# A change to a kernel

A Trainium2 kernel in raw Bass. Each change is traced through the code before it is run; then its result is given, and at the end why.

## The inputs

From the reference program:

~~~python
kernel_name = 'mk_conv_attn_hybrid_d2_conv_nchw512_r4_e19f9f'
~~~

The reference program's inputs, by name, type and shape:

~~~text
x: float32 [16, 128, 16, 16]
L0_conv_Wq: float32 [128, 128, 3, 3]
L0_conv_Wk: float32 [128, 128, 3, 3]
L0_conv_Wv: float32 [128, 128, 3, 3]
L0_conv_Wc: float32 [128, 128, 3, 3]
L0_conv_gamma: float32 [128]
L0_conv_beta: float32 [128]
L1_attn_wq_s: float32 [128, 128]
L1_attn_wk_s: float32 [128, 128]
L1_attn_wv_r: float32 [128, 32]
L1_attn_wq_r: float32 [128, 128]
L1_attn_wk_ret: float32 [16, 16]
L1_attn_w_out: float32 [128, 128]
L1_ffn_Wg: float32 [128, 8]
L1_ffn_W1: float32 [8, 128, 512]
L1_ffn_W2: float32 [8, 512, 128]
~~~

## The kernel

This version passes the check below. Parts that the changes do not touch are left out, as marked.

~~~python
from contextlib import ExitStack
import concourse.bass as bass
from concourse import mybir
F32 = mybir.dt.float32
F32R = mybir.dt.float32r
I32 = mybir.dt.int32
U32 = mybir.dt.uint32
ALU = mybir.AluOpType
ACT = mybir.ActivationFunctionType
AX = mybir.AxisListType
P = 128
NI, HW = 16, 16
PIX = HW * HW
TOK = NI * PIX
PAD = HW + 2
CH = 512
NCH = TOK // CH
G = CH // P
TAPS = [(dy, dx) for dy in range(3) for dx in range(3)]
NEG = -1.0e30
EPS = 1e-5
def f32(ap):
    return ap.bitcast(F32)
def need(eng, semaphore, count):
    if not isinstance(count, int) or count > 0:
        eng.wait_ge(semaphore, count)
# ... lines 27 to 40 left out
        scores = sb("scores", [P, G, P], where=ctx)
# ... lines 42 to 134 left out
            def exponent(c):
                act.wait_ge(shifted, c + 1)
                need(act, probs_ready, c)
                nc.scalar.activation(expd[:, :, :], scores[:, :, :], ACT.Exp, scale=scale).then_inc(a_exp, 1)
# ... lines 139 to 238 left out
            def turn(c):
                pe.wait_ge(probs_ready, c + 1)
                need(pe, probs_t_ready, c)
                for g in range(G):
                    last = pe.transpose(ps_pt[:, g * P:(g + 1) * P], probs[:, g, :], ident[:, :])
                last.then_inc(probs_turned, 1)
# ... lines 245 to 270 left out
def image_norm(nc, sb, sem, bank, pad_h, pad_l, virt, gamma, beta, ones, norm_a, norm_b):
    with ExitStack() as ctx:
# ... lines 273 to 291 left out
        def _(sp):
            sp.dma_start(gb[:, 0:1], gamma).then_inc(gb_loaded, 16)
            sp.dma_start(gb[:, 1:2], beta).then_inc(gb_loaded, 16)
# ... lines 295 to 306 left out
        def _(dve):
# ... lines 308 to 320 left out
            dve.wait_ge(var_summed, 2)
            nc.vector.tensor_scalar(var[:, :], bank[1][:, 0:NI], EPS, None, ALU.add).then_inc(b_steps, 1)
            dve.wait_ge(rstd_done, 1)
            dve.wait_ge(gb_loaded, 32)
            nc.vector.tensor_scalar(norm_a[:, :], norm_a[:, :], gb[:, 0:1], None, ALU.mult).then_inc(b_steps, 1)
            dve.wait_ge(b_steps, 5)
            nc.vector.tensor_tensor(off[:, :], mu[:, :], norm_a[:, :], ALU.mult).then_inc(b_steps, 1)
            dve.wait_ge(b_steps, 6)
            nc.vector.tensor_scalar(norm_b[:, :], off[:, :], -1.0, gb[:, 1:2], ALU.mult, ALU.add).then_inc(b_steps, 1)
        @block.tensor
        def _(pe):
            pe.wait_ge(b_consts, 2)
            pe.wait_ge(chan_done, NI)
            pe.matmul(bank[0][:, 0:NI], ones[:, :], chan[:, :, 0], start=True, stop=True).then_inc(mean_summed, 1)
            pe.wait_ge(var_summed, 1)
            pe.matmul(bank[1][:, 0:NI], ones[:, :], off[:, :], start=True, stop=True).then_inc(var_summed, 1)
def token_attention(nc, sb, sem, bank, pad_h, pad_l, resid, virt, z2_h, z2_l, logits, ident, wc_h, wc_l, norm_a,
                    norm_b, d_wqs, d_wks, d_wvr, d_wqrT, d_wkretT, d_wout, d_wg):
    S, D = 8, 16
    NP = S // 2
    NR = 160
    RV = 34
    RVW = 96
    with ExitStack() as ctx:
# ... lines 345 to 362 left out
        q_l = sb("q_l", [P, CH], F32R, ctx)
        k_h = sb("k_h", [P, CH], F32R, ctx)
        k_l = sb("k_l", [P, CH], F32R, ctx)
        q_stack = sb("q_stack", [P, NP, CH], F32R, ctx)
        k_stack = sb("k_stack", [P, S, CH], F32R, ctx)
        one_rows = sb("one_rows", [P, 2, CH], where=ctx)
        rvx = sb("rvx", [P, G, RVW], where=ctx)
        r_query = virt[:, :].rearrange("p n h w -> p (n h w)").rearrange("p (g j f) -> p g j f", j=G, f=P)
        s_max = sb("s_max", [P, 2, S], where=ctx)
        m_split = sb("m_split", [P, 2, S, 2], F32R, ctx)
        m_rows = sb("m_rows", [2 * S, PIX], F32R, ctx)
        expd = sb("s_expd", [P, 2, 2, PIX], where=ctx)
        ret = sb("ret", [P, 2, S, 2, RV], where=ctx)
        prod = sb("prod", [P, 2, S, D], where=ctx)
        sim = sb("sim", [P, 2, S], where=ctx)
        r_inv = sb("r_inv", [P, 2, S], where=ctx)
        r_gate = sb("r_gate", [P, 2, S], where=ctx)
        o_tok = sb("o_tok", [P, G, P], where=ctx)
        o_t = sb("o_t", [P, CH], where=ctx)
        ln_stats = sb("ln_stats", [P, G, 6], where=ctx)
        ln_mv = sb("ln_mv", [P, G, 2], where=ctx)
        ln_var = sb("ln_var", [P, G], where=ctx)
# ... lines 385 to 393 left out
        ones_steps = sem("ones_steps")
        stack_init = sem("stack_init")
# ... lines 396 to 413 left out
        q_ready = sem("q_ready")
        k_ready = sem("k_ready")
        tok_done = sem("tok_done")
        tok_copied = sem("tok_copied")
        stacked = [sem("stacked0"), sem("stacked1")]
        s_done = sem("s_done")
        max_done = sem("max_done")
        m_steps = sem("m_steps")
        m_turned = sem("m_turned")
        m_ready = sem("m_ready")
        m_moved = sem("m_moved")
        st_done = sem("st_done")
        exp_done = sem("exp_done")
        pv_done = sem("pv_done")
# ... lines 428 to 438 left out
        z2_ready = sem("z2_ready")
        routed = sem("routed")
        logits_kept = sem("logits_kept")
        t2_chunk, z2_tok, z2_f = sb("t2_chunk", [P, CH], where=ctx), sb("z2_tok", [P, G, P], where=ctx), \
            sb("z2_f", [P, CH], where=ctx)
        img_h = pad_h[:, :].rearrange("p (n h w) -> p n h w", n=NI, h=PAD)
        img_l = pad_l[:, :].rearrange("p (n h w) -> p n h w", n=NI, h=PAD)
        ps_conv, ps_s, ps_st, ps_pv, ps_x = bank[0], bank[1:3], bank[3:5], bank[5:7], bank[7]
        WLOADS = 6
        STACK = 16 * (3 * NP + 3 * S)
        RS, LS = 10, 3
        block = ctx.enter_context(nc.Block())
        def chunk(tensor, g):
            return tensor[:, bass.ds(g * CH, CH)]
        @block.sync
        def _(sp):
            for dst, src in ((wq, d_wqs), (wk, d_wks), (wvr, d_wvr), (wqr_t, d_wqrT), (wout, d_wout), (wg, d_wg)):
                sp.dma_start(dst[:, :], src).then_inc(a_loaded, 16)
            sp.wait_ge(blocks_zeroed, 1)
            for s in range(S):
                at = slice(s * D, (s + 1) * D)
                sp.dma_start(ret_blocks[at, at], d_wkretT).then_inc(blocks_loaded, 16)
            def stack(g, b):
                tok = slice(b * PIX, (b + 1) * PIX)
                if b == 0:
                    sp.wait_ge(q_ready, g + 1)
                else:
                    need(sp, st_done, 2 * S * g)
                for p in range(NP):
                    for slot, part in enumerate((q_h, q_l, q_h)):
                        sp.dma_start(f32(q_stack[32 * slot:32 * slot + 32, p, tok]), f32(part[32 * p:32 * p + 32, tok])
                                     ).then_inc(stacked[b], 16)
                if b == 0:
                    sp.wait_ge(k_ready, g + 1)
                for s in range(S):
                    for slot, part in enumerate((k_h, k_h, k_l)):
                        row = 32 * slot + D * (s % 2)
                        sp.dma_start(f32(k_stack[row:row + D, s, tok]), f32(part[D * s:D * s + D, tok])
                                     ).then_inc(stacked[b], 16)
            def move_max(g, b):
                sp.wait_ge(m_ready, 2 * g + b + 1)
                for p in range(NP):
                    sp.dma_start(f32(q_stack[96:100, p, b * PIX:(b + 1) * PIX]), f32(m_rows[4 * p:4 * p + 4, :])
                                 ).then_inc(m_moved, 16)
            def body(g, last=False):
                move_max(g, 0)
                move_max(g, 1)
                if not last:
                    stack(g + 1, 0)
                    stack(g + 1, 1)
            sp.wait_ge(stack_init, NP + 1)
            stack(0, 0)
            stack(0, 1)
            body(0)
            with sp.Fori(1, NCH - 1) as g:
                body(g)
            body(NCH - 1, last=True)
        @block.gpsimd
        def _(pool):
            pool.memset(ret_blocks[:, :], 0.0).then_inc(blocks_zeroed, 1)
            pool.memset(power[:, :], -0.5).then_inc(c_consts, 1)
            pool.memset(rvx[:, :, 2 * D:RVW], 1.0).then_inc(c_consts, 1)
            pool.memset(f32(k_stack[:, :, :]), 0.0).then_inc(stack_init, 1)
            pool.wait_ge(blocks_zeroed, 1)
            pool.wait_ge(c_consts, 2)
            pool.wait_ge(stack_init, 1)
            pool.memset(one_rows[96:100], 1.0).then_inc(ones_steps, 1)
            pool.wait_ge(ones_steps, 1)
            pool.affine_select(out=one_rows[96:100], in_=one_rows[96:100], compare_op=ALU.is_ge, fill=0.0, base=0,
                               pattern=[[-2, 2], [0, CH]], channel_multiplier=1).then_inc(ones_steps, 1)
            pool.wait_ge(ones_steps, 2)
            pool.affine_select(out=one_rows[96:100], in_=one_rows[96:100], compare_op=ALU.is_ge, fill=0.0, base=1,
                               pattern=[[2, 2], [0, CH]], channel_multiplier=-1).then_inc(ones_steps, 1)
            pool.wait_ge(ones_steps, 3)
            for p in range(NP):
                pool.tensor_copy(k_stack[96:100, 2 * p:2 * p + 2, :], one_rows[96:100]).then_inc(stack_init, 1)
                pool.wait_ge(stack_init, p + 2)
            def rstd(n):
                pool.wait_ge(ln_steps, LS * n + 3)
                pool.tensor_tensor(ln_rstd[:, :], ln_var[:, :], power[:, :], ALU.pow).then_inc(ln_power, 1)
# ... lines 519 to 523 left out
        def _(act):
            def normalise(n):
                nc.scalar.activation(virt[:, n], virt[:, n], ACT.Relu, scale=norm_a[:, n:n + 1],
                                     bias=norm_b[:, n:n + 1]).then_inc(y_done, 1)
            def high(n):
                act.wait_ge(y_done, n + 1)
                nc.scalar.activation(img_h[:, n, 1:1 + HW, 1:1 + HW], virt[:, n], ACT.Copy).then_inc(y_high, 1)
            for n in range(NI):
                normalise(n)
# ... lines 533 to 535 left out
            act.wait_ge(a_loaded, 16 * WLOADS)
            nc.scalar.activation(wq_h[:, :], wq[:, :], ACT.Copy, scale=float(D) ** -0.5).then_inc(wa_high, 1)
            nc.scalar.activation(wk_h[:, :], wk[:, :], ACT.Copy).then_inc(wa_high, 1)
            def keep_t(g):
                act.wait_ge(t_ready, g + 1)
                nc.scalar.activation(chunk(resid, g), t_chunk[:, :], ACT.Copy).then_inc(t_kept, 1)
            def split_zt(g):
                act.wait_ge(z_turned, g + 1)
                nc.scalar.activation(zt[:, :], ps_conv[:, :], ACT.Copy).then_inc(zt_steps, 1)
                act.wait_ge(zt_steps, 2 * g + 1)
                nc.scalar.activation(zt_h[:, :], zt[:, :], ACT.Copy).then_inc(zt_steps, 1)
            def split_qk(g):
                if not (isinstance(g, int) and g == 0):
                    for b in range(2):
                        act.wait_ge(stacked[b], STACK * g)
                act.wait_ge(q_done, g + 1)
                nc.scalar.activation(q_h[:, :], ps_x[:, :], ACT.Copy).then_inc(q_high, 1)
                act.wait_ge(k_done, g + 1)
                nc.scalar.activation(k_h[:, :], ps_conv[:, :], ACT.Copy).then_inc(k_high, 1)
            def keep_tok(g, half):
                act.wait_ge(tok_done, 2 * g + half + 1)
                need(act, pv_done, 2 * S * g)
                src = (ps_x, ps_conv)[half][:, 0:2 * NR].rearrange("p (j f) -> p j f", j=2)
                two = slice(2 * half, 2 * half + 2)
                nc.scalar.activation(r_query[:, g, two, :], src[:, :, 0:P], ACT.Copy).then_inc(tok_copied, 1)
                nc.scalar.activation(rvx[:, two, 0:2 * D], src[:, :, P:NR], ACT.Copy).then_inc(tok_copied, 1)
            def exponent(g, b, s):
                act.wait_ge(st_done, 2 * S * g + S * b + s + 1)
                need(act, pv_done, 2 * S * g + S * b + s - 1)
                nc.scalar.activation(expd[:, s % 2].rearrange("p a i -> p (a i)"), ps_st[s % 2][:, :], ACT.Exp
                                     ).then_inc(exp_done, 1)
            def keep_ret(g, b, half):
                act.wait_ge(pv_done, 2 * S * g + S * b + 4 * half + 4)
                need(act, ret_steps, RS * (2 * g + b - 1))
                nc.scalar.activation(ret[:, b, 4 * half:4 * half + 4].rearrange("p s i f -> p (s i f)"),
                                     ps_pv[half][:, 0:8 * RV], ACT.Copy).then_inc(ret_copied, 1)
            def gate(g, b):
                act.wait_ge(ret_steps, RS * (2 * g + b) + 4)
                nc.scalar.activation(r_gate[:, :, :], sim[:, :, :], ACT.Exp, scale=-1.0).then_inc(gate_exp, 1)
            def keep_o(g):
                act.wait_ge(o_turned, g + 1)
                nc.scalar.activation(o_t[:, :], ps_x[:, :], ACT.Copy).then_inc(o_t_ready, 1)
            def keep_t2(g):
                act.wait_ge(t2_ready, g + 1)
                nc.scalar.activation(chunk(resid, g), t2_chunk[:, :], ACT.Copy).then_inc(t2_kept, 1)
            def split_z2(g):
                act.wait_ge(z2_turned, g + 1)
                nc.scalar.activation(z2_f[:, :], ps_x[:, :], ACT.Copy).then_inc(z2_steps, 1)
                act.wait_ge(z2_steps, 2 * g + 1)
                nc.scalar.activation(chunk(z2_h, g), z2_f[:, :], ACT.Copy).then_inc(z2_steps, 1)
            def body(g, first=False, last=False):
                if not first:
                    gate(g - 1, 1)
                if not last:
                    keep_t(g + 1)
                for s in range(S):
                    exponent(g, 0, s)
                    if not first:
                        if s == 0:
                            keep_o(g - 1)
                        if s == 2:
                            keep_t2(g - 1)
                        if s == 5:
                            split_z2(g - 1)
                keep_ret(g, 0, 0)
                keep_ret(g, 0, 1)
                for s in range(S):
                    exponent(g, 1, s)
                    if s == 1:
                        gate(g, 0)
                    if not last and s == 2:
                        split_zt(g + 1)
                    if not last and s == 4:
                        split_qk(g + 1)
                    if s == 5:
                        keep_ret(g, 1, 0)
                keep_ret(g, 1, 1)
                if not last:
                    keep_tok(g + 1, 0)
                    keep_tok(g + 1, 1)
# ... lines 616 to 618 left out
            split_qk(0)
            keep_tok(0, 0)
            keep_tok(0, 1)
            body(0, first=True)
            with act.Fori(1, NCH - 1) as g:
                body(g)
            body(NCH - 1, last=True)
            gate(NCH - 1, 1)
            keep_o(NCH - 1)
            keep_t2(NCH - 1)
            split_z2(NCH - 1)
        @block.vector
        def _(dve):
            def low(n):
                dve.wait_ge(y_high, n + 1)
                inside = img_l[:, n, 1:1 + HW, 1:1 + HW]
# ... lines 635 to 639 left out
            nc.vector.scalar_tensor_tensor(wq_l[:, :], wq[:, :], float(D) ** -0.5, f32(wq_h[:, :]), ALU.mult,
                                           ALU.subtract).then_inc(wa_ready, 1)
            dve.wait_ge(wa_high, 2)
            nc.vector.tensor_tensor(wk_l[:, :], wk[:, :], f32(wk_h[:, :]), ALU.subtract).then_inc(wa_ready, 1)
            nc.vector.tensor_tensor(w_tok[:, P:P + D], wvr[:, 0:D], wvr[:, D:2 * D], ALU.subtract
                                    ).then_inc(w_tok_ready, 1)
# ... lines 646 to 655 left out
            def layer_norm(n, turned, count, dst):
                dve.wait_ge(turned, count)
                for j in range(G):
                    last = nc.vector.bn_stats(ln_stats[:, j, :], ps_x[:, j * P:(j + 1) * P])
                last.then_inc(ln_steps, 1)
                dve.wait_ge(ln_steps, LS * n + 1)
                nc.vector.memset(ln_var[:, :], 0.0)
                for j in range(G):
                    last = nc.vector.bn_aggr(ln_mv[:, j, :], ln_stats[:, j, :])
                last.then_inc(ln_steps, 1)
                dve.wait_ge(ln_steps, LS * n + 2)
                nc.vector.tensor_scalar(ln_var[:, :], ln_mv[:, :, 1], EPS, None, ALU.add).then_inc(ln_steps, 1)
                dve.wait_ge(ln_power, n + 1)
                for j in range(G):
                    last = nc.vector.tensor_scalar(dst[:, j, :], ps_x[:, j * P:(j + 1) * P], ln_mv[:, j, 0:1],
                                                   ln_rstd[:, j:j + 1], ALU.subtract, ALU.mult)
                last.then_inc(z_ready, 1)
            def low_zt(g):
                dve.wait_ge(zt_steps, 2 * g + 2)
                nc.vector.tensor_tensor(zt_l[:, :], zt[:, :], f32(zt_h[:, :]), ALU.subtract).then_inc(zt_ready, 1)
            def low_qk(g):
                dve.wait_ge(q_high, g + 1)
                nc.vector.tensor_tensor(q_l[:, :], ps_x[:, :], f32(q_h[:, :]), ALU.subtract).then_inc(q_ready, 1)
                dve.wait_ge(k_high, g + 1)
                nc.vector.tensor_tensor(k_l[:, :], ps_conv[:, :], f32(k_h[:, :]), ALU.subtract).then_inc(k_ready, 1)
            def row_max(g, b, s):
                dve.wait_ge(s_done, 2 * S * g + S * b + s + 1)
                nc.vector.tensor_reduce(s_max[:, :, s], ps_s[s % 2][:, :].rearrange("p (a j) -> p a j", a=2), AX.X,
                                        ALU.max).then_inc(max_done, 1)
            def split_max(g, b):
                dve.wait_ge(max_done, 2 * S * g + S * b + S)
                nc.vector.tensor_scalar(m_split[:, :, :, 0], s_max[:, :, :], -1.0, None, ALU.mult).then_inc(m_steps, 1)
                dve.wait_ge(m_steps, 2 * (2 * g + b) + 1)
                nc.vector.scalar_tensor_tensor(m_split[:, :, :, 1], s_max[:, :, :], -1.0, f32(m_split[:, :, :, 0]),
                                               ALU.mult, ALU.subtract).then_inc(m_steps, 1)
                dve.wait_ge(m_turned, 2 * g + b + 1)
                need(dve, m_moved, 16 * NP * (2 * g + b))
                nc.vector.tensor_copy(m_rows[:, :], ps_x[0:2 * S, 0:PIX]).then_inc(m_ready, 1)
            def retrieve(g, b):
                r = ret[:, b].rearrange("p s i f -> p i s f")
                diff, value1, total = r[:, :, :, 0:D], r[:, :, :, D:2 * D], r[:, :, :, 2 * D]
                query = r_query[:, g, 2 * b:2 * b + 2, :].rearrange("p i (s d) -> p i s d", s=S)
                base = RS * (2 * g + b)
                wide = [P, 2, S, D]
                need(dve, ret_steps, base)
                dve.wait_ge(ret_copied, 2 * (2 * g + b) + 2)
                nc.vector.reciprocal(r_inv[:, :, :], total).then_inc(ret_steps, 1)
                nc.vector.tensor_tensor(prod[:, :, :, :], diff, query, ALU.mult).then_inc(ret_steps, 1)
                dve.wait_ge(ret_steps, base + 2)
                nc.vector.tensor_reduce(sim[:, :, :], prod[:, :, :, :], AX.X, ALU.add).then_inc(ret_steps, 1)
                dve.wait_ge(ret_steps, base + 3)
                nc.vector.tensor_tensor(sim[:, :, :], sim[:, :, :], r_inv[:, :, :], ALU.mult).then_inc(ret_steps, 1)
                dve.wait_ge(gate_exp, 2 * g + b + 1)
                nc.vector.tensor_scalar(r_gate[:, :, :], r_gate[:, :, :], 1.0, None, ALU.add).then_inc(ret_steps, 1)
                dve.wait_ge(ret_steps, base + 5)
                nc.vector.reciprocal(r_gate[:, :, :], r_gate[:, :, :]).then_inc(ret_steps, 1)
                dve.wait_ge(ret_steps, base + 6)
                nc.vector.tensor_tensor(prod[:, :, :, :], diff, r_gate[:, :, :].unsqueeze(3).broadcast_to(wide),
                                        ALU.mult).then_inc(ret_steps, 1)
                dve.wait_ge(ret_steps, base + 7)
                nc.vector.tensor_tensor(prod[:, :, :, :], prod[:, :, :, :], value1, ALU.add).then_inc(ret_steps, 1)
                dve.wait_ge(ret_steps, base + 8)
                need(dve, o_turned, g)
                nc.vector.tensor_tensor(o_tok[:, 2 * b:2 * b + 2, :].rearrange("p i (s d) -> p i s d", s=S),
                                        prod[:, :, :, :], r_inv[:, :, :].unsqueeze(3).broadcast_to(wide),
                                        ALU.mult).then_inc(ret_steps, 2)
            def add_attention(g):
                dve.wait_ge(out_done, g + 1)
                nc.vector.tensor_tensor(t2_chunk[:, :], ps_x[:, :], chunk(resid, g), ALU.add).then_inc(t2_ready, 1)
            def low_z2(g):
                dve.wait_ge(z2_steps, 2 * g + 2)
                nc.vector.tensor_tensor(chunk(z2_l, g), z2_f[:, :], f32(chunk(z2_h, g)), ALU.subtract
                                        ).then_inc(z2_ready, 1)
            def keep_logits(g):
                dve.wait_ge(routed, g + 1)
                nc.vector.tensor_copy(logits[:, bass.ds(g * G, G), :],
                                      ps_x[:, 0:G * S].rearrange("p (j e) -> p j e", j=G)).then_inc(logits_kept, 1)
            def body(g, first=False, last=False):
                for s in range(S):
                    row_max(g, 0, s)
                    if s == 3 and not first:
                        retrieve(g - 1, 1)
                split_max(g, 0)
                for s in range(S):
                    row_max(g, 1, s)
                    if s == 0 and not last:
                        add_conv(g + 1)
                    if not first:
                        if s == 1:
                            add_attention(g - 1)
                        if s == 3:
                            layer_norm(2 * g, t2_turned, g, z2_tok)
                        if s == 6:
                            low_z2(g - 1)
                        if s == 7:
                            keep_logits(g - 1)
                split_max(g, 1)
                if not last:
                    layer_norm(1 if first else 2 * g + 1, t_turned, g + 2, z_tok)
                retrieve(g, 0)
                if not last:
                    low_zt(g + 1)
                    low_qk(g + 1)
            add_conv(0)
            layer_norm(0, t_turned, 1, z_tok)
            low_zt(0)
            low_qk(0)
            body(0, first=True)
            with dve.Fori(1, NCH - 1) as g:
                body(g)
            body(NCH - 1, last=True)
            retrieve(NCH - 1, 1)
            add_attention(NCH - 1)
            layer_norm(2 * NCH - 1, t2_turned, NCH, z2_tok)
# ... lines 770 to 772 left out
        def _(pe):
            def conv_taps(g, taps):
# ... lines 775 to 782 left out
                if taps[-1] == 8:
                    last.then_inc(conv_done, 1)
            def turn(dst, src, signal):
                for j in range(G):
                    last = pe.transpose(dst[:, j * P:(j + 1) * P], src[:, j * P:(j + 1) * P], ident[:, :])
                last.then_inc(signal, 1)
            def flat(t):
                return t[:, :, :].rearrange("p j f -> p (j f)")
            def head_turn(g):
                pe.wait_ge(t_ready, g + 1)
                turn(ps_x, t_chunk, t_turned)
            def head_turn_back(g, norm):
                pe.wait_ge(z_ready, norm)
                turn(ps_conv, flat(z_tok), z_turned)
            def head_project(g):
                pe.wait_ge(zt_ready, g + 1)
                split_product(pe, ps_x[:, :], wq_h[:, :], wq_l[:, :], zt_h[:, :], zt_l[:, :], True, True
                              ).then_inc(q_done, 1)
                split_product(pe, ps_conv[:, :], wk_h[:, :], wk_l[:, :], zt_h[:, :], zt_l[:, :], True, True
                              ).then_inc(k_done, 1)
# ... lines 803 to 807 left out
                        last = pe.matmul(ps[:, j * NR:(j + 1) * NR], zt[:, at:at + P], w_tok[:, :], start=True,
                                         stop=True)
                    last.then_inc(tok_done, 1)
            def scores(g, b, s):
                if s == 0:
                    pe.wait_ge(stacked[b], STACK * (g + 1))
                need(pe, max_done, 2 * S * g + S * b + s - 1)
                at = b * PIX
                for i in range(2):
                    last = pe.matmul(ps_s[s % 2][:, i * PIX:(i + 1) * PIX],
                                     q_stack[0:96, s // 2, at + i * P:at + (i + 1) * P],
                                     k_stack[0:96, s, at:at + PIX], start=True, stop=True)
                last.then_inc(s_done, 1)
            def turn_max(g, b, free, count):
                pe.wait_ge(m_steps, 2 * (2 * g + b) + 2)
                need(pe, free, count)
                for i in range(2):
                    src = f32(m_split[:, i].rearrange("p s t -> p (s t)"))
                    last = pe.transpose(ps_x[0:2 * S, i * P:(i + 1) * P], src, ident[:, :])
                last.then_inc(m_turned, 1)
            def shifted_scores(g, b, s):
                if s == 0:
                    pe.wait_ge(m_moved, 16 * NP * (2 * g + b + 1))
                need(pe, exp_done, 2 * S * g + S * b + s - 1)
                at = b * PIX
                for i in range(2):
                    last = pe.matmul(ps_st[s % 2][:, i * PIX:(i + 1) * PIX],
                                     k_stack[0:100, s, at + i * P:at + (i + 1) * P],
                                     q_stack[0:100, s // 2, at:at + PIX], start=True, stop=True)
                last.then_inc(st_done, 1)
            def retrieve(g, b, s):
                pe.wait_ge(exp_done, 2 * S * g + S * b + s + 1)
                if s % 4 == 0:
                    need(pe, ret_copied, 2 * (2 * g + b - 1) + s // 4 + 1)
                if s == 0 and b == 0:
                    pe.wait_ge(tok_copied, 4 * g + 4)
                for i in range(2):
                    at = ((s % 4) * 2 + i) * RV
                    for a in range(2):
                        last = pe.matmul(ps_pv[s // 4][:, at:at + RVW], expd[:, s % 2, a, i * P:(i + 1) * P],
                                         rvx[:, 2 * b + a, :], start=(a == 0), stop=(a == 1))
                last.then_inc(pv_done, 1)
            def tail_turn(g):
                pe.wait_ge(ret_steps, RS * (2 * g + 2))
                pe.wait_ge(m_ready, 2 * g + 3 if not (isinstance(g, int) and g == NCH - 1) else 2 * NCH)
                turn(ps_x, flat(o_tok), o_turned)
            def tail_out(g):
                pe.wait_ge(o_t_ready, g + 1)
                pe.matmul(ps_x[:, :], wout[:, :], o_t[:, :], start=True, stop=True).then_inc(out_done, 1)
            def tail_turn2(g):
                pe.wait_ge(t2_ready, g + 1)
                turn(ps_x, t2_chunk, t2_turned)
# ... lines 860 to 862 left out
            def tail_route(g):
                pe.wait_ge(z2_steps, 2 * g + 1)
                for j in range(G):
                    last = pe.matmul(ps_x[:, j * S:(j + 1) * S], z2_f[:, j * P:(j + 1) * P], wg[:, :], start=True,
                                     stop=True)
                last.then_inc(routed, 1)
            def body(g, first=False, last=False):
                for s in range(S):
                    scores(g, 0, s)
                    if not last:
                        conv_taps(g + 1, range(s, s + 1) if s < 7 else range(7, 9))
                turn_max(g, 0, tok_copied, 4 * g + 2)
                for s in range(S):
                    shifted_scores(g, 0, s)
                    scores(g, 1, s)
                    if s:
                        retrieve(g, 0, s - 1)
                    if not first:
                        if s == 0:
                            tail_turn(g - 1)
                        if s == 1:
                            tail_out(g - 1)
                        if s == 2:
                            tail_turn2(g - 1)
                        if s == 5:
                            tail_turn_back(g - 1, 2 * g + 1)
                        if s == 6:
                            tail_route(g - 1)
                retrieve(g, 0, S - 1)
                turn_max(g, 1, *((m_ready, 1) if first else (logits_kept, g)))
                if not last:
                    pe.wait_ge(m_ready, 2 * g + 2)
                    head_turn(g + 1)
                for s in range(S):
                    shifted_scores(g, 1, s)
                    if s:
                        retrieve(g, 1, s - 1)
                    if not last and s == 2:
                        head_turn_back(g + 1, 2 if first else 2 * g + 2)
                    if not last and s == 4:
                        head_project(g + 1)
                retrieve(g, 1, S - 1)
                if not last:
                    head_tokens(g + 1)
            pe.wait_ge(a_loaded, 16 * WLOADS)
            pe.wait_ge(blocks_loaded, 16 * S)
            pe.matmul(ps_x[:, 0:P], wqr_t[:, :], ret_blocks[:, :], start=True, stop=True).then_inc(folded, 1)
            conv_taps(0, range(9))
            pe.wait_ge(w_tok_ready, 3)
            pe.wait_ge(wa_ready, 2)
            head_turn(0)
            head_turn_back(0, 1)
            head_project(0)
            head_tokens(0)
            body(0, first=True)
            with pe.Fori(1, NCH - 1) as g:
                body(g)
            body(NCH - 1, last=True)
            tail_turn(NCH - 1)
            tail_out(NCH - 1)
            tail_turn2(NCH - 1)
            tail_turn_back(NCH - 1, 2 * NCH)
            tail_route(NCH - 1)
def experts(nc, sb, sem, bank, resid, z2_h, z2_l, logits, ident, f_w1, f_w2, out):
    E, FB = 8, 4
    NK = E * FB
    NT = NCH * G
    HR, YR = 4, 2
    with ExitStack() as ctx:
# ... lines 932 to 939 left out
        first = sb("first", [P, NT], where=ctx)
# ... lines 941 to 1014 left out
            def body(g, last=False):
                for k in range(NK):
                    silu(g, k)
                    if k == NK // 4 and not last:
                        stage_weights(g + 1)
                    if k == NK - 5 and not last:
                        high_weights(g + 1)
# ... lines 1022 to 1083 left out
            def body(g, slot, turn, last=False):
                for k in range(NK):
                    scale(g, k)
                    if k == NK - 4 and not last:
                        low_weights(g + 1)
                finish(g, slot, turn)
# ... lines 1090 to 1098 left out
        def _(pe):
# ... lines 1100 to 1129 left out
            LEAD = 3
            def body(g, last=False):
                for k in range(NK):
                    if k + LEAD < NK:
                        if (k + LEAD) % FB == 0:
                            spread_weight(g, (k + LEAD) // FB)
                        up(g, k + LEAD)
                    elif not last:
                        if k + LEAD == NK:
                            spread_weight(g + 1, 0)
                        up(g + 1, k + LEAD - NK)
                    down(g, k)
                    if k == NK // 2 and not last:
                        turn_weights(g + 1)
# ... lines 1144 to 1153 left out
def mixed_kernel(nc, x_chwn, x_cnhw, w_qkv, w_c, gamma, beta, wqs, wks, wvr, wqrT, wkretT, wout, wg, f_w1, f_w2, out):
    with ExitStack() as ctx:
        def sb(name, shape, dt=F32, where=ctx):
            return where.enter_context(nc.sbuf_tensor(name, shape, dt))
        def sem(name):
            return ctx.enter_context(nc.semaphore(name))
        bank = [ctx.enter_context(nc.psum_tensor(f"bank{i}", [P, CH], F32)) for i in range(8)]
# ... lines 1161 to 1163 left out
        ident = sb("ident", [P, P])
# ... lines 1165 to 1179 left out
_INS = ["x_chwn", "x_cnhw", "w_qkv", "w_c", "gamma", "beta", "wqs", "wks", "wvr", "wqrT", "wkretT", "wout", "wg",
        "w1", "w2"]
def kernel(x, L0_conv_Wq, L0_conv_Wk, L0_conv_Wv, L0_conv_Wc, L0_conv_gamma, L0_conv_beta, L1_attn_wq_s,
# ... lines 1183 to 1191 left out
        np.stack([taps(w) for w in (L0_conv_Wq, L0_conv_Wk, L0_conv_Wv)], axis=1), taps(L0_conv_Wc),
# ... lines 1193 to 1199 left out
    for name, a in zip(_INS, laid):
        arrays[f"in_{name}"] = np.ascontiguousarray(a)
        args.append(nc.dram_tensor(f"in_{name}", a.shape, mybir.dt.from_np(a.dtype), kind="ExternalInput").ap())
    args.append(nc.dram_tensor("out", (P, TOK), F32, kind="ExternalOutput").ap())
# ... lines 1204 to 1207 left out
~~~

## The check

Each version is built for the chip and then run in the instruction-level simulator with its race detector on. The run must end, and the outputs must be finite and agree with the reference within bounds. A version can fail by a data race, a semaphore race, a deadlock, NaN or inf, wrong values, a read of memory that it has not written, or a refusal by the build. The simulator fills memory that was never written with NaN and refuses most reads of bytes that still belong to an earlier tile.

## Change 1, to the kernel above

~~~diff
--- before.py
+++ after.py
@@ -363,14 +363,14 @@
         q_l = sb("q_l", [P, CH], F32R, ctx)
         k_h = sb("k_h", [P, CH], F32R, ctx)
         k_l = sb("k_l", [P, CH], F32R, ctx)
-        q_stack = sb("q_stack", [P, NP, CH], F32R, ctx)
-        k_stack = sb("k_stack", [P, S, CH], F32R, ctx)
-        one_rows = sb("one_rows", [P, 2, CH], where=ctx)
+        q_stack = sb("q_stack", [P, 2, NP, CH], F32R, ctx)
+        k_stack = sb("k_stack", [P, 2, S, CH], F32R, ctx)
+        one_rows = sb("one_rows", [P, 2], where=ctx)
         rvx = sb("rvx", [P, G, RVW], where=ctx)
         r_query = virt[:, :].rearrange("p n h w -> p (n h w)").rearrange("p (g j f) -> p g j f", j=G, f=P)
         s_max = sb("s_max", [P, 2, S], where=ctx)
-        m_split = sb("m_split", [P, 2, S, 2], F32R, ctx)
-        m_rows = sb("m_rows", [2 * S, PIX], F32R, ctx)
+        s_neg = sb("s_neg", [P, 2, S], where=ctx)
+        m_split = sb("m_split", [P, 2, NP, 32], F32R, ctx)
         expd = sb("s_expd", [P, 2, 2, PIX], where=ctx)
         ret = sb("ret", [P, 2, S, 2, RV], where=ctx)
         prod = sb("prod", [P, 2, S, D], where=ctx)
@@ -415,13 +415,13 @@
         k_ready = sem("k_ready")
         tok_done = sem("tok_done")
         tok_copied = sem("tok_copied")
-        stacked = [sem("stacked0"), sem("stacked1")]
+        stacked = sem("stacked")
         s_done = sem("s_done")
         max_done = sem("max_done")
         m_steps = sem("m_steps")
         m_turned = sem("m_turned")
-        m_ready = sem("m_ready")
-        m_moved = sem("m_moved")
+        m_even = sem("m_even")
+        m_odd = sem("m_odd")
         st_done = sem("st_done")
         exp_done = sem("exp_done")
         pv_done = sem("pv_done")
@@ -458,61 +458,47 @@
             for s in range(S):
                 at = slice(s * D, (s + 1) * D)
                 sp.dma_start(ret_blocks[at, at], d_wkretT).then_inc(blocks_loaded, 16)
-            def stack(g, b):
-                tok = slice(b * PIX, (b + 1) * PIX)
-                if b == 0:
-                    sp.wait_ge(q_ready, g + 1)
-                else:
-                    need(sp, st_done, 2 * S * g)
+            def stack(g, ring):
+                sp.wait_ge(q_ready, g + 1)
                 for p in range(NP):
                     for slot, part in enumerate((q_h, q_l, q_h)):
-                        sp.dma_start(f32(q_stack[32 * slot:32 * slot + 32, p, tok]), f32(part[32 * p:32 * p + 32, tok])
-                                     ).then_inc(stacked[b], 16)
-                if b == 0:
-                    sp.wait_ge(k_ready, g + 1)
+                        sp.dma_start(f32(q_stack[32 * slot:32 * slot + 32, ring, p]), f32(part[32 * p:32 * p + 32, :])
+                                     ).then_inc(stacked, 16)
+                sp.wait_ge(k_ready, g + 1)
                 for s in range(S):
                     for slot, part in enumerate((k_h, k_h, k_l)):
                         row = 32 * slot + D * (s % 2)
-                        sp.dma_start(f32(k_stack[row:row + D, s, tok]), f32(part[D * s:D * s + D, tok])
-                                     ).then_inc(stacked[b], 16)
-            def move_max(g, b):
-                sp.wait_ge(m_ready, 2 * g + b + 1)
-                for p in range(NP):
-                    sp.dma_start(f32(q_stack[96:100, p, b * PIX:(b + 1) * PIX]), f32(m_rows[4 * p:4 * p + 4, :])
-                                 ).then_inc(m_moved, 16)
-            def body(g, last=False):
-                move_max(g, 0)
-                move_max(g, 1)
-                if not last:
-                    stack(g + 1, 0)
-                    stack(g + 1, 1)
-            sp.wait_ge(stack_init, NP + 1)
+                        sp.dma_start(f32(k_stack[row:row + D, ring, s]), f32(part[D * s:D * s + D, :])
+                                     ).then_inc(stacked, 16)
+            sp.wait_ge(stack_init, 2 + 2 * NP)
             stack(0, 0)
-            stack(0, 1)
-            body(0)
-            with sp.Fori(1, NCH - 1) as g:
-                body(g)
-            body(NCH - 1, last=True)
+            stack(1, 1)
+            with sp.Fori(1, NCH // 2) as pair:
+                stack(2 * pair, 0)
+                stack(2 * pair + 1, 1)
         @block.gpsimd
         def _(pool):
             pool.memset(ret_blocks[:, :], 0.0).then_inc(blocks_zeroed, 1)
             pool.memset(power[:, :], -0.5).then_inc(c_consts, 1)
             pool.memset(rvx[:, :, 2 * D:RVW], 1.0).then_inc(c_consts, 1)
-            pool.memset(f32(k_stack[:, :, :]), 0.0).then_inc(stack_init, 1)
+            pool.memset(f32(k_stack[:, :, :, :]), 0.0).then_inc(stack_init, 1)
+            pool.memset(f32(m_split[:, :, :, :]), 0.0).then_inc(stack_init, 1)
             pool.wait_ge(blocks_zeroed, 1)
             pool.wait_ge(c_consts, 2)
-            pool.wait_ge(stack_init, 1)
+            pool.wait_ge(stack_init, 2)
             pool.memset(one_rows[96:100], 1.0).then_inc(ones_steps, 1)
             pool.wait_ge(ones_steps, 1)
             pool.affine_select(out=one_rows[96:100], in_=one_rows[96:100], compare_op=ALU.is_ge, fill=0.0, base=0,
-                               pattern=[[-2, 2], [0, CH]], channel_multiplier=1).then_inc(ones_steps, 1)
+                               pattern=[[-2, 2]], channel_multiplier=1).then_inc(ones_steps, 1)
             pool.wait_ge(ones_steps, 2)
             pool.affine_select(out=one_rows[96:100], in_=one_rows[96:100], compare_op=ALU.is_ge, fill=0.0, base=1,
-                               pattern=[[2, 2], [0, CH]], channel_multiplier=-1).then_inc(ones_steps, 1)
+                               pattern=[[2, 2]], channel_multiplier=-1).then_inc(ones_steps, 1)
             pool.wait_ge(ones_steps, 3)
-            for p in range(NP):
-                pool.tensor_copy(k_stack[96:100, 2 * p:2 * p + 2, :], one_rows[96:100]).then_inc(stack_init, 1)
-                pool.wait_ge(stack_init, p + 2)
+            for n in range(2 * NP):
+                ring, p = n // NP, n % NP
+                pool.tensor_copy(k_stack[96:100, ring, 2 * p:2 * p + 2, :],
+                                 one_rows[96:100].unsqueeze(2).broadcast_to([4, 2, CH])).then_inc(stack_init, 1)
+                pool.wait_ge(stack_init, n + 3)
             def rstd(n):
                 pool.wait_ge(ln_steps, LS * n + 3)
                 pool.tensor_tensor(ln_rstd[:, :], ln_var[:, :], power[:, :], ALU.pow).then_inc(ln_power, 1)
@@ -546,8 +532,7 @@
                 nc.scalar.activation(zt_h[:, :], zt[:, :], ACT.Copy).then_inc(zt_steps, 1)
             def split_qk(g):
                 if not (isinstance(g, int) and g == 0):
-                    for b in range(2):
-                        act.wait_ge(stacked[b], STACK * g)
+                    act.wait_ge(stacked, STACK * g)
                 act.wait_ge(q_done, g + 1)
                 nc.scalar.activation(q_h[:, :], ps_x[:, :], ACT.Copy).then_inc(q_high, 1)
                 act.wait_ge(k_done, g + 1)
@@ -559,6 +544,11 @@
                 two = slice(2 * half, 2 * half + 2)
                 nc.scalar.activation(r_query[:, g, two, :], src[:, :, 0:P], ACT.Copy).then_inc(tok_copied, 1)
                 nc.scalar.activation(rvx[:, two, 0:2 * D], src[:, :, P:NR], ACT.Copy).then_inc(tok_copied, 1)
+            def place_max(g, b, ring):
+                act.wait_ge(m_turned, 2 * g + b + 1)
+                for p in (2, 3):
+                    nc.scalar.activation(q_stack[96:100, ring, p, b * PIX:(b + 1) * PIX],
+                                         ps_x[32 * p:32 * p + 4, 0:PIX], ACT.Copy).then_inc(m_odd, 1)
             def exponent(g, b, s):
                 act.wait_ge(st_done, 2 * S * g + S * b + s + 1)
                 need(act, pv_done, 2 * S * g + S * b + s - 1)
@@ -583,9 +573,10 @@
                 nc.scalar.activation(z2_f[:, :], ps_x[:, :], ACT.Copy).then_inc(z2_steps, 1)
                 act.wait_ge(z2_steps, 2 * g + 1)
                 nc.scalar.activation(chunk(z2_h, g), z2_f[:, :], ACT.Copy).then_inc(z2_steps, 1)
-            def body(g, first=False, last=False):
+            def body(g, ring, first=False, last=False):
                 if not first:
                     gate(g - 1, 1)
+                place_max(g, 0, ring)
                 if not last:
                     keep_t(g + 1)
                 for s in range(S):
@@ -599,6 +590,7 @@
                             split_z2(g - 1)
                 keep_ret(g, 0, 0)
                 keep_ret(g, 0, 1)
+                place_max(g, 1, ring)
                 for s in range(S):
                     exponent(g, 1, s)
                     if s == 1:
@@ -619,10 +611,13 @@
             split_qk(0)
             keep_tok(0, 0)
             keep_tok(0, 1)
-            body(0, first=True)
-            with act.Fori(1, NCH - 1) as g:
-                body(g)
-            body(NCH - 1, last=True)
+            body(0, 0, first=True)
+            body(1, 1)
+            with act.Fori(1, NCH // 2 - 1) as pair:
+                body(2 * pair, 0)
+                body(2 * pair + 1, 1)
+            body(NCH - 2, 0)
+            body(NCH - 1, 1, last=True)
             gate(NCH - 1, 1)
             keep_o(NCH - 1)
             keep_t2(NCH - 1)
@@ -682,15 +677,21 @@
                 dve.wait_ge(s_done, 2 * S * g + S * b + s + 1)
                 nc.vector.tensor_reduce(s_max[:, :, s], ps_s[s % 2][:, :].rearrange("p (a j) -> p a j", a=2), AX.X,
                                         ALU.max).then_inc(max_done, 1)
-            def split_max(g, b):
-                dve.wait_ge(max_done, 2 * S * g + S * b + S)
-                nc.vector.tensor_scalar(m_split[:, :, :, 0], s_max[:, :, :], -1.0, None, ALU.mult).then_inc(m_steps, 1)
-                dve.wait_ge(m_steps, 2 * (2 * g + b) + 1)
-                nc.vector.scalar_tensor_tensor(m_split[:, :, :, 1], s_max[:, :, :], -1.0, f32(m_split[:, :, :, 0]),
-                                               ALU.mult, ALU.subtract).then_inc(m_steps, 1)
-                dve.wait_ge(m_turned, 2 * g + b + 1)
-                need(dve, m_moved, 16 * NP * (2 * g + b))
-                nc.vector.tensor_copy(m_rows[:, :], ps_x[0:2 * S, 0:PIX]).then_inc(m_ready, 1)
+            def split_max(g, b, ring):
+                image = 2 * g + b
+                high = m_split[:, :, :, 0:4:2].rearrange("p i q a -> p (i q) a")
+                low = m_split[:, :, :, 1:4:2].rearrange("p i q a -> p (i q) a")
+                minus = s_neg[:, :, :].rearrange("p i (q a) -> p (i q) a", a=2)
+                dve.wait_ge(max_done, S * image + S)
+                nc.vector.tensor_scalar(s_neg[:, :, :], s_max[:, :, :], -1.0, None, ALU.mult).then_inc(m_steps, 1)
+                dve.wait_ge(m_steps, 3 * image + 1)
+                nc.vector.tensor_copy(high, minus).then_inc(m_steps, 1)
+                dve.wait_ge(m_steps, 3 * image + 2)
+                nc.vector.tensor_tensor(low, minus, f32(high), ALU.subtract).then_inc(m_steps, 1)
+                dve.wait_ge(m_turned, image + 1)
+                for p in (0, 1):
+                    nc.vector.tensor_copy(q_stack[96:100, ring, p, b * PIX:(b + 1) * PIX],
+                                          ps_x[32 * p:32 * p + 4, 0:PIX]).then_inc(m_even, 1)
             def retrieve(g, b):
                 r = ret[:, b].rearrange("p s i f -> p i s f")
                 diff, value1, total = r[:, :, :, 0:D], r[:, :, :, D:2 * D], r[:, :, :, 2 * D]
@@ -730,12 +731,12 @@
                 dve.wait_ge(routed, g + 1)
                 nc.vector.tensor_copy(logits[:, bass.ds(g * G, G), :],
                                       ps_x[:, 0:G * S].rearrange("p (j e) -> p j e", j=G)).then_inc(logits_kept, 1)
-            def body(g, first=False, last=False):
+            def body(g, ring, first=False, last=False):
                 for s in range(S):
                     row_max(g, 0, s)
                     if s == 3 and not first:
                         retrieve(g - 1, 1)
-                split_max(g, 0)
+                split_max(g, 0, ring)
                 for s in range(S):
                     row_max(g, 1, s)
                     if s == 0 and not last:
@@ -749,7 +750,7 @@
                             low_z2(g - 1)
                         if s == 7:
                             keep_logits(g - 1)
-                split_max(g, 1)
+                split_max(g, 1, ring)
                 if not last:
                     layer_norm(1 if first else 2 * g + 1, t_turned, g + 2, z_tok)
                 retrieve(g, 0)
@@ -760,10 +761,13 @@
             layer_norm(0, t_turned, 1, z_tok)
             low_zt(0)
             low_qk(0)
-            body(0, first=True)
-            with dve.Fori(1, NCH - 1) as g:
-                body(g)
-            body(NCH - 1, last=True)
+            body(0, 0, first=True)
+            body(1, 1)
+            with dve.Fori(1, NCH // 2 - 1) as pair:
+                body(2 * pair, 0)
+                body(2 * pair + 1, 1)
+            body(NCH - 2, 0)
+            body(NCH - 1, 1, last=True)
             retrieve(NCH - 1, 1)
             add_attention(NCH - 1)
             layer_norm(2 * NCH - 1, t2_turned, NCH, z2_tok)
@@ -808,32 +812,35 @@
                         last = pe.matmul(ps[:, j * NR:(j + 1) * NR], zt[:, at:at + P], w_tok[:, :], start=True,
                                          stop=True)
                     last.then_inc(tok_done, 1)
-            def scores(g, b, s):
-                if s == 0:
-                    pe.wait_ge(stacked[b], STACK * (g + 1))
+            def scores(g, b, s, ring):
+                if s == 0 and b == 0:
+                    pe.wait_ge(stacked, STACK * (g + 1))
                 need(pe, max_done, 2 * S * g + S * b + s - 1)
                 at = b * PIX
                 for i in range(2):
                     last = pe.matmul(ps_s[s % 2][:, i * PIX:(i + 1) * PIX],
-                                     q_stack[0:96, s // 2, at + i * P:at + (i + 1) * P],
-                                     k_stack[0:96, s, at:at + PIX], start=True, stop=True)
+                                     q_stack[0:96, ring, s // 2, at + i * P:at + (i + 1) * P],
+                                     k_stack[0:96, ring, s, at:at + PIX], start=True, stop=True)
                 last.then_inc(s_done, 1)
             def turn_max(g, b, free, count):
-                pe.wait_ge(m_steps, 2 * (2 * g + b) + 2)
+                pe.wait_ge(m_steps, 3 * (2 * g + b) + 3)
                 need(pe, free, count)
                 for i in range(2):
-                    src = f32(m_split[:, i].rearrange("p s t -> p (s t)"))
-                    last = pe.transpose(ps_x[0:2 * S, i * P:(i + 1) * P], src, ident[:, :])
+                    src = f32(m_split[:, i].rearrange("p q c -> p (q c)"))
+                    last = pe.transpose(ps_x[:, i * P:(i + 1) * P], src, ident[:, :])
                 last.then_inc(m_turned, 1)
-            def shifted_scores(g, b, s):
+            def max_placed(image):
+                pe.wait_ge(m_even, 2 * image + 2)
+                pe.wait_ge(m_odd, 2 * image + 2)
+            def shifted_scores(g, b, s, ring):
                 if s == 0:
-                    pe.wait_ge(m_moved, 16 * NP * (2 * g + b + 1))
+                    max_placed(2 * g + b)
                 need(pe, exp_done, 2 * S * g + S * b + s - 1)
                 at = b * PIX
                 for i in range(2):
                     last = pe.matmul(ps_st[s % 2][:, i * PIX:(i + 1) * PIX],
-                                     k_stack[0:100, s, at + i * P:at + (i + 1) * P],
-                                     q_stack[0:100, s // 2, at:at + PIX], start=True, stop=True)
+                                     k_stack[0:100, ring, s, at + i * P:at + (i + 1) * P],
+                                     q_stack[0:100, ring, s // 2, at:at + PIX], start=True, stop=True)
                 last.then_inc(st_done, 1)
             def retrieve(g, b, s):
                 pe.wait_ge(exp_done, 2 * S * g + S * b + s + 1)
@@ -849,7 +856,8 @@
                 last.then_inc(pv_done, 1)
             def tail_turn(g):
                 pe.wait_ge(ret_steps, RS * (2 * g + 2))
-                pe.wait_ge(m_ready, 2 * g + 3 if not (isinstance(g, int) and g == NCH - 1) else 2 * NCH)
+                if not (isinstance(g, int) and g == NCH - 1):
+                    max_placed(2 * g + 2)
                 turn(ps_x, flat(o_tok), o_turned)
             def tail_out(g):
                 pe.wait_ge(o_t_ready, g + 1)
@@ -866,15 +874,15 @@
                     last = pe.matmul(ps_x[:, j * S:(j + 1) * S], z2_f[:, j * P:(j + 1) * P], wg[:, :], start=True,
                                      stop=True)
                 last.then_inc(routed, 1)
-            def body(g, first=False, last=False):
+            def body(g, ring, first=False, last=False):
                 for s in range(S):
-                    scores(g, 0, s)
+                    scores(g, 0, s, ring)
                     if not last:
                         conv_taps(g + 1, range(s, s + 1) if s < 7 else range(7, 9))
                 turn_max(g, 0, tok_copied, 4 * g + 2)
                 for s in range(S):
-                    shifted_scores(g, 0, s)
-                    scores(g, 1, s)
+                    shifted_scores(g, 0, s, ring)
+                    scores(g, 1, s, ring)
                     if s:
                         retrieve(g, 0, s - 1)
                     if not first:
@@ -889,12 +897,15 @@
                         if s == 6:
                             tail_route(g - 1)
                 retrieve(g, 0, S - 1)
-                turn_max(g, 1, *((m_ready, 1) if first else (logits_kept, g)))
+                if first:
+                    turn_max(g, 1, m_odd, 2)
+                else:
+                    turn_max(g, 1, logits_kept, g)
                 if not last:
-                    pe.wait_ge(m_ready, 2 * g + 2)
+                    max_placed(2 * g + 1)
                     head_turn(g + 1)
                 for s in range(S):
-                    shifted_scores(g, 1, s)
+                    shifted_scores(g, 1, s, ring)
                     if s:
                         retrieve(g, 1, s - 1)
                     if not last and s == 2:
@@ -914,10 +925,13 @@
             head_turn_back(0, 1)
             head_project(0)
             head_tokens(0)
-            body(0, first=True)
-            with pe.Fori(1, NCH - 1) as g:
-                body(g)
-            body(NCH - 1, last=True)
+            body(0, 0, first=True)
+            body(1, 1)
+            with pe.Fori(1, NCH // 2 - 1) as pair:
+                body(2 * pair, 0)
+                body(2 * pair + 1, 1)
+            body(NCH - 2, 0)
+            body(NCH - 1, 1, last=True)
             tail_turn(NCH - 1)
             tail_out(NCH - 1)
             tail_turn2(NCH - 1)
~~~

### Trace

1. Hunks in diff order.
- Buffers: `q_stack` becomes [P,2,NP,CH], `k_stack` [P,2,S,CH], `one_rows` [P,2]. `s_neg` is new, `m_split` is [P,2,NP,32], and `m_rows` goes.
- Semaphores: one `stacked` replaces two. `m_even`/`m_odd` replace `m_ready`/`m_moved`.
- SP: `stack(g, ring)` moves whole chunks. `move_max` and the `st_done` wait go.
- Pool: also clears `m_split`, and fills rows 96:100 of both rings with eight copies.
- ACT: `split_qk` waits on the single `stacked`. `place_max` copies PSUM quadrants 2 and 3 of `ps_x` (bank 7) into `q_stack`.
- DVE: `split_max` takes three counted steps and copies quadrants 0 and 1.
- PE: ring indices, a 128-row `turn_max`, and `max_placed`.
- Loops: ACT, DVE and PE run chunks 0, 1, then pairs 1..2 (chunks 2..5), then 6, 7. SP runs 0, 1, then pairs 1..3.

2. Does the start-up count agree? The `k_stack` and `m_split` memsets bring `stack_init` to 2, then eight copies wait for 3..10. SP waits for `2 + 2 * NP` = 10, which matches. DVE's first `m_split` write follows `max_done`, `s_done`, `stacked` and that SP wait, so the clear precedes it.

3. Do the one-rows keep their meaning? With channel c in 0..3 and column a, the selects keep c-2a >= 0 and 1+2a-c >= 0, so c is 2a or 2a+1. The old rows were 2s+t, with `4*p:4*p+4` for pair p. Now column 32q+c holds high and low of head 2q, then of 2q+1, and after transposition partition 32p+c holds the same. The merges "(i q)" have strides 128 and 32 in `m_split`, 8 and 2 in `s_neg`, so they collapse. Values agree.

4. May `stack(g+1)` overwrite a ring that is still read? It reuses chunk g-1's ring. For g=2, `stack(3,1)` waits `q_ready` 4, from `low_qk(3)` after `q_high` 4. ACT issues `split_qk(3)` inside its body(2), after `exponent(2,0,...)` waited for `st_done` counts beyond all of chunk 1. That covers the last shifted-score read of chunk 1, and the score reads precede it on PE, whose matmuls complete in program order by the Trainium skill's page "TensorE: Matmul & The Clock Gate". The removed `st_done` wait is covered.

5. Can the shared `stacked` mix chunks? STACK is 16*(12+24) = 576. Chunk g+1's DMAs need `q_ready` g+2, and ACT waits `act.wait_ge(stacked, STACK * g)` (for its own chunk) before the `q_h` overwrite. Thus 576 is full before the second chunk adds, 1152 before the third, 4608 at the end. Neither a partial count nor an early overwrite of `q_h`, `q_l`, `k_h` or `k_l` arises.

6. Bank 7: can ACT and DVE collide? Both read after `m_turned`, DVE partitions 0..3 and 32..35, ACT 64..67 and 96..99. The Trainium skill's page "PSUM — Partial Sum Buffer" says different quadrants of one bank run clean. PE overwrites bank 7 only after `max_placed`: image 2g before `tail_turn(g-1)`, image 2g+1 before `head_turn(g+1)`. In chunk 0, `turn_max(g, 1, m_odd, 2)` comes after `shifted_scores(0,0,0)` waited for both counts at 2. At the end, `shifted_scores(7,1,0)` waited for 32 and 32 before `tail_turn(7)`.

7. Does the new ACT position deadlock? `place_max(g,0)` waits `m_turned` 2g+1, which needs `split_max(g,0)`. DVE meets `retrieve(g-1,1)` at s=3, and its `gate_exp` comes from `gate(g-1,1)`, issued just before `place_max`. `place_max(g,1)` follows both `keep_ret(g,0,*)`. PE's `turn_max(g,1)` needs exponents (g,0,*) already issued, and `logits_kept` g needs `split_z2(g-1)`, issued at s=5. No printed cycle appears. The waits in `conv_taps`, `add_conv` and `tail_turn_back` are partly left out and stay open.

8. Are the DVE reuses ordered? `s_neg`, then high, then low have waits 3n+1 and 3n+2, and PE waits 3n+3. The next image's writes follow the `m_turned` wait, which follows PE's reads of `m_split`. Operands start at partitions 96 and 32p, and the outputs are SBUF F32R. These pass.

9. Does it fit? Growth per partition: `q_stack` +8192, `k_stack` +16384, `one_rows` -4088, `m_rows` -1024, `m_split` +896, `s_neg` +64, in all +20424. The only dtypes imported are four bytes wide.
Passed in: two pads 41472; `resid`, `virt`, `z2_h`, `z2_l` 65536; logits 1024; ident 512; `wc_h`, `wc_l` 9216; norms 128. Sum 117888, taking the unprinted tensors as separate.
Printed locals after the change: `q_l`, `k_h`, `k_l` 6144; stacks 49152; `one_rows` 8; `rvx` 1536; `s_max`, `s_neg` 128; `m_split` 1024; `expd` 4096; `ret` 4352; `prod` 1024; `sim`, `r_inv`, `r_gate` 192; `o_tok`, `o_t` 4096; LN 144; the last three 6144. Sum 78040.

10. Names used but allocated in left-out lines: `q_h`, `t_chunk`, `z_tok`, `zt`, `zt_h`, `zt_l` 12288; `wq`, `wk` and their splits 3072; `wvr` 128; `w_tok` 640; `wqr_t`, `ret_blocks`, `wout` 1536; `wg` 32; `ln_rstd`, `power` 32. Sum 17728. Total 117888+78040+17728 = 213656 bytes. The Trainium skill's "SBUF — State Buffer" page gives about 208 KiB usable, 212992 bytes, after the descriptor scratch. The excess is 664 bytes; before the change the total was 193232 and fitted. Aliasing among the passed-in tensors, or a smaller scratch set in left-out lines, would remove the excess.

11. Weighing: the order, counts, values and bank accesses close on printed lines. The riskiest new access, the two-engine read of bank 7, closes through `max_placed` and separate quadrants. What remains is the SBUF total, a few hundred bytes over the usable space on the sizes derived. An allocation refusal at build precedes anything in the simulator, so the forecast is a refusal for lack of space, with real doubt from the unseen allocations.

Verdict before the run: the build refuses it (chance of passing: 46 in 100).

### Result

The version was refused by the build.

~~~text
AssertionError: ran out of SBUF while allocating tensor z2_f (dt.float32[128, 512]); need 2048B, have 640B (base=228704, top=229344)
  line 1218, in kernel: mixed_kernel(nc, *args)
  line 1191, in mixed_kernel: token_attention(nc, sb, sem, bank, pad_h, pad_l, resid, virt, z2_h, z2_l, logits, ident, wc_h, wc_l, norm_a,
  line 443, in token_attention: sb("z2_f", [P, CH], where=ctx)
  line 1171, in sb: return where.enter_context(nc.sbuf_tensor(name, shape, dt))
~~~

## Trying a fix

Steps 9 and 10 found it. `z2_f` needs 2048 bytes, but 229344 - 228704 leaves 640: 1408 short, not 664, after the enlarged `q_stack` and `k_stack`. Letting `z2_tok` share equally shaped `o_tok` frees 2048 and keeps both rings, because their uses alternate.

~~~diff
--- before.py
+++ after.py
@@ -440,5 +440,5 @@
         routed = sem("routed")
         logits_kept = sem("logits_kept")
-        t2_chunk, z2_tok, z2_f = sb("t2_chunk", [P, CH], where=ctx), sb("z2_tok", [P, G, P], where=ctx), \
+        t2_chunk, z2_tok, z2_f = sb("t2_chunk", [P, CH], where=ctx), o_tok, \
             sb("z2_f", [P, CH], where=ctx)
         img_h = pad_h[:, :].rearrange("p (n h w) -> p n h w", n=NI, h=PAD)
~~~

The base falls to 226656, so `z2_f` fits with 640 bytes left. `layer_norm` writes the shared tile after `t2_turned`, behind `o_turned`. `retrieve(g, 0)` follows `low_z2(g - 1)`, whose `z2_steps` wait follows `z2_turned` in `split_z2`. That order likely covers the left-out read in `tail_turn_back`. The remaining risk is a fault that the refusal hid, in the pair loops' dynamic addresses or the two-engine reads of bank 7. Chance of passing: 80 in 100.

The patched version passed the check.

The run confirms that the freed 2048 bytes make room and that the change, its hidden waits included, passes the check; the patched version was not run on a chip. The patch cures the space fault. It adds no wait and gives up no part of the change, only separate storage for the two tiles. The forecast's order around `tail_turn_back` was marked likely, resting on left-out lines. `o_t` and `z2_f`, both [P, CH], might share instead, which would also free 2048 bytes; that was not run, and its order too rests partly on the left-out `tail_turn_back`.

## Why change 1 failed

The deciding rule is that every tensor must fit between base and top while all the others in scope stay allocated; it comes from the message. The Trainium skill's page "SBUF — State Buffer" gives 224 KiB active per partition and about 208 KiB usable. Before the change the buffers were 20424 B smaller, so 19016 B were left after this allocation, padding aside.

On a chip. The build refuses this version, so no program exists and nothing reaches a chip.

The trace in hindsight. The forecast was right, and by the right cause: step 9 recounts to +20424 B and step 10 compares the total with the space. One figure is shown false by the message, and step 11 repeats it as "a few hundred bytes over". Step 10 says "The excess is 664 bytes", which misses 744 B of the real shortage. Of these, 32 likely lie in the top, which is 32 B below 224 KiB; the other 712 are likely tensors in left-out lines or padding, in which case step 10's totals of 213656 and 193232 are each low by about that much. Steps 9 and 10 rested on unprinted shapes, such as `wc_h` and the pads, and on assumed separateness. The result settles step 10's doubt about aliasing or smaller scratch: neither made enough room. The refused version never ran, so its result left step 7's unseen waits open; the patched version keeps those waits and ended without a deadlock.

To carry over. When a change doubles large SBUF buffers into rings, total the bytes per partition against the usable space, and count a sum that ends within a few hundred bytes as over or under only after allowing for tensors not printed.
